# A change to a kernel

A Trainium2 kernel in raw Bass. Each change is traced through the code before it is run; then its result is given, and at the end why.

## The inputs

From the reference program:

~~~python
kernel_name = 'mk_macaron_d1_jaxref_r4_9d5a06'
~~~

The reference program's inputs, by name, type and shape:

~~~text
L0_attn_x: float32 [4, 1024, 256]
L0_attn_lnq_s: float32 [256]
L0_attn_lnq_b: float32 [256]
L0_attn_Wq: float32 [256, 1024]
L0_attn_bq: float32 [1024]
L0_attn_lnk_s: float32 [256]
L0_attn_lnk_b: float32 [256]
L0_attn_Wk: float32 [256, 1024]
L0_attn_bk: float32 [1024]
L0_attn_lnv_s: float32 [256]
L0_attn_lnv_b: float32 [256]
L0_attn_Wv: float32 [256, 1024]
L0_attn_bv: float32 [1024]
L0_attn_Wo: float32 [1024, 256]
L0_attn_bo: float32 [256]
L0_attn_lnm_s: float32 [256]
L0_attn_lnm_b: float32 [256]
L0_attn_W1: float32 [256, 512]
L0_attn_b1: float32 [512]
L0_attn_W2: float32 [512, 256]
L0_attn_b2: float32 [256]
L0_ffn_gate_W: float32 [256, 8]
L0_ffn_W1: float32 [8, 256, 128]
L0_ffn_b1: float32 [8, 128]
L0_ffn_W2: float32 [8, 128, 256]
L0_ffn_b2: float32 [8, 256]
L0_ffn_Ws1: float32 [256, 128]
L0_ffn_bs1: float32 [128]
L0_ffn_Ws2: float32 [128, 256]
L0_ffn_bs2: float32 [256]
L0_ffn_route_scale: float32 []
~~~

## The kernel

This version passes the check below. Parts that the changes do not touch are left out, as marked.

~~~python
from contextlib import ExitStack
import numpy as np
import concourse.bass as bass
from concourse import mybir
F32 = mybir.dt.float32
F32R = mybir.dt.float32r
U32 = mybir.dt.uint32
ALU = mybir.AluOpType
ACT = mybir.ActivationFunctionType
AX = mybir.AxisListType
P = 128
B, S, D = 4, 1024, 256
# ... lines 13 to 19 left out
BT = 512
NT = BT // P
NB = TOK // BT
# ... lines 23 to 48 left out
        self.first = Room(57, 48)
# ... lines 50 to 75 left out
def ffn_phase(nc, turns, tag, src, dst, w, tail):
# ... lines 77 to 87 left out
    if tail:
# ... lines 89 to 100 left out
        kept.update(ident=ident, b2s=b2s, mhalf=mhalf, b1=b1, gwp=gwp, rsc=rsc, iota=iota, ebase=ebase, bias=bias,
                    w1=w1_kept, w2=w2_kept, sel=sel_kept, small=rooms.small.at, last=rooms.kept.at)
# ... lines 103 to 120 left out
        res = m.sb("res", [P, NT, D], room=rooms.tail)
        zz = m.sb("zz", [P, NT, D], room=rooms.tail)
        zn = m.sb("zn", [P, NT, D], room=rooms.tail)
# ... lines 124 to 131 left out
        zrs = m.sb("zrs", [P, NT], room=rooms.small)
        zshift = m.sb("zshift", [P, NT], room=rooms.small)
        HID_BANK, GBC_BANK, ACC_BANK, AUX_BANK = 0, 2, 4, 6
    else:
# ... lines 136 to 143 left out
        res = m.sb("res", [P, NT, D], room=rooms.wide)
# ... lines 145 to 175 left out
    names = ("veps x_in xres bn stats rstd xn xT_ps xT_hi xT_lo logits neg expneg "
             "gate gpad gT_ps gst hid gelu gbc gated h_hi h_lo out res res_out padded "
             "gf gates_out gates_in0 gates_in1")
    if tail:
        names += " gate_in w1_in w2_in gw_hi w_hi rounded gw_lo w_lo b2_stack kept"
        names += " z_veps z_bn z_stats z_rs z_rstd z zn zT_ps zT_hi zT_lo zT_out z_out qkv_in v_in sel_in scaled summed qs qkv_hi qkv_lo qkv_out bias_ps bias"
# ... lines 182 to 195 left out
    STEADY = dict(up_x=0, logits=1, neg=2, choices=3, gates=4, up_gates=6, gf=6, stack=6)
    FIRST = dict(stats=1, norm=2, up_x=3, logits=4, neg=5, choices=7, gates=7, up_gates=8, stack=8) if tail else \
        dict(stats=0, norm=1, up_x=2, logits=3, neg=4, choices=6, gates=7, up_gates=8, stack=8)
# ... lines 199 to 216 left out
    def on_sync(sp):
# ... lines 218 to 258 left out
        def store_rows(i, to):
            sp.wait_ge(s["res"], i * 2 + 2)
            sp.dma_start(to, res[:]).then_inc(s["res_out"], 16)
        def store_z(i, to):
            sp.wait_ge(s["z"], i + 1)
            sp.dma_start(to, zz[:]).then_inc(s["z_out"], 16)
# ... lines 265 to 276 left out
        def body(i, par):
# ... lines 278 to 289 left out
            if has(i, -1):
                sp.wait_ge(s["res"], i * 2)
            if has(i):
                sp.dma_start(xres[:], again).then_inc(s["xres"], 16)
            if has(i, -1):
                store_rows(i - 1, to)
            if has(i, 2):
                sp.wait_ge(s["xn"], i + 2)
                sp.dma_start(xin[:, par], ahead).then_inc(s["x_in"], 16)
            if tail and has(i, -1):
                store_z(i - 1, z_to)
            if has(i, 1) and not (isinstance(i, int) and i == 0):
                gates_across(i, counts)
        def store_qkv(k):
            sp.wait_ge(s["qkv_lo"], (k + 1) * DC)
            sp.dma_start(tail["w_split"][k], qkv_s[:].bitcast(F32)).then_inc(s["qkv_out"], 16)
        if tail:
            first_loads()
        else:
            whole.mlp["sync"](sp, dict(weights=weights_back, second=second_back, rows=rows_ahead))
        body(0, 0)
        if tail:
            store_qkv(0)
            store_qkv(1)
        body(1, 1)
        if tail:
            keep_weights()
        with sp.Fori(0, (NB - 4) // 2) as it:
            body(it * 2 + 2, 0)
            body(it * 2 + 3, 1)
        body(NB - 2, 0)
        if tail:
            store_qkv(2)
        body(NB - 1, 1)
        if not tail:
            store_rows(NB - 1, rows_of(dst, NB - 1))
            sp.wait_ge(s["res_out"], NB * 16 + 16)
            sp.wait_ge(s["w1_back"], 32)
            sp.wait_ge(s["w2_back"], 16)
        return dict(store_zT_ahead=lambda: store_zT(NB - 2, zT_rows(NB - 2)),
                    store_rows=lambda: store_rows(NB - 1, rows_of(dst, NB - 1)),
                    store_z=lambda: store_z(NB - 1, rows_of(tail["z"], NB - 1)),
                    store_zT=lambda: store_zT(NB - 1, zT_rows(NB - 1)))
    def on_scalar(act):
        def normalise(to, x, rstd, shift_, counted, tiles=range(NT)):
            for t in tiles:
# ... lines 336 to 345 stand in the diff
        def qkv_hi(k, c):
            if k == 0 and c == 0:
                act.wait_ge(s["qkv_in"], 64)
                act.wait_ge(s["qs"], 1)
            if k > 0 and c == 0:
                act.wait_ge(s["qkv_out"], k * 16)
            if k == 2 and c == 0:
                act.wait_ge(s["v_in"], 16)
            act.activation(qkv_s[:, c, 0], qkv_in[:, k, c], ACT.Identity, scale=ln[:, k, c, 0:1])\
                .then_inc(s["qkv_hi"], 1)
        def bias_product(k):
            act.wait_ge(s["qkv_lo"], (k + 1) * DC)
            act.activation(qkv_in[:, k, 1], qkv_in[:, k, 1], ACT.Identity, scale=ln[:, k, 1, 1:2]).then_inc(s["scaled"], 1)
        def xt_hi(i, par, ps=aux):
            for c in range(DC):
                act.wait_ge(s["xT_ps"], i * DC + c + 1)
                act.activation(xT[:, par, c, 0], ps[:, c], ACT.Identity).then_inc(s["xT_hi"], 1)
        def gate_copy(i):
            act.wait_ge(s["gT_ps"], i + 1)
            if not on_pe(i - 1):
                act.wait_ge(s["gates_out"], (i - 2) * 16)
            act.activation(gf[EXACT:EXACT + E], up_bank(i - 1)[EXACT:EXACT + E, 0], ACT.Identity).then_inc(s["gf"], 1)
        def zt_hi(i, c, ps):
            act.wait_ge(s["zT_ps"], i * DC + c + 1)
            if c == 0:
                act.wait_ge(s["zT_out"], i * 16 + 16)
            act.activation(zT[:, c, 0], ps, ACT.Identity).then_inc(s["zT_hi"], 1)
        def hi(i, e, first):
            if e >= 3 or not first:
                act.wait_ge(s["out"], i * NE + e - 2)
            if shared(e):
                act.wait_ge(s["gelu"], i * NE + e + 1)
                from_ = act_out
            else:
                act.wait_ge(s["gated"], i * E + e)
                from_ = gated
            act.activation(hp[:, e % 3, 0], from_[:, e % 3], ACT.Identity).then_inc(s["h_hi"], 1)
        def body(i, par, first, last):
            for e in range(NE):
                act.wait_ge(s["hid"], i * NE + e + 1)
                if e >= 3 or not first:
                    act.wait_ge(s["h_lo"], i * NE + e - 2)
                act.activation(act_out[:, e % 3], hid[:, (par + e) % 2], ACT.Gelu,
                               bias=b1[:, weights_of(e):weights_of(e) + 1]).then_inc(s["gelu"], 1)
                if tail or first:
                    if e > 0:
                        hi(i, e - 1, first)
                    elif not first:
                        hi(i - 1, E, False)
                else:
                    if e == 0 and isinstance(i, int) and i == 1:
                        hi(0, E, False)
                    hi(i, e, first)
                if now("up_x", e, first) and not last:
                    xt_hi(i + 1, 1 - par, up_bank(i))
                if now("gf", e, first) and not last:
                    gate_copy(i + 1)
                if e == 4 and tail and not first:
                    z_norm(i - 1)
                if e == 7 and tail and not first:
                    zn_norm(i - 1)
                if e == 8 and tail and not first:
                    for c in range(DC):
                        zt_hi(i - 1, c, aux[:, c])
                if tail and (first or last):
                    for k, c in QKV_AT.get((first, e), ()):
                        qkv_hi(k, c)
                if tail and last and e in PRODUCTS_AT:
                    bias_product(PRODUCTS_AT[e])
        if tail:
            act.sem_inc(s["z_out"], 16)
            act.sem_inc(s["zT_out"], 16)
            act.preload_act_table(ACT.Exp)
            act.wait_ge(s["gate_in"], 64)
            act.activation(gwp[:, :, 0, :], gw_in[:].rearrange("p (c e) -> p c e", c=DC), ACT.Identity)\
                .then_inc(s["gw_hi"], 1)
            act.wait_ge(s["w1_in"], 32)
            act.activation(w1p[:, 0], w1_in[:], ACT.Identity).then_inc(s["w_hi"], 1)
            xt_hi(0, 0)
            act.wait_ge(s["sel_in"], 80)
            act.activation(b2s[:], b2_in[:], ACT.Identity).then_inc(s["rounded"], 1)
            act.activation(sel[:], sel_in[:], ACT.Identity).then_inc(s["rounded"], 1)
            act.wait_ge(s["w2_in"], 16)
            act.activation(w2p[:, 0], w2_in[:], ACT.Identity).then_inc(s["w_hi"], 1)
            act.wait_ge(s["neg"], 1)
            act.activation(nl[:], nl[:], ACT.Exp).then_inc(s["expneg"], 1)
            act.preload_act_table(ACT.Gelu)
        else:
            whole.mlp["scalar"](act, dict(xt_hi=lambda: xt_hi(0, 0)))
            act.preload_act_table(ACT.Gelu)
# ... lines 436 to 442 stand in the diff
            pool.memset(b2_in[:], 0.0)
            pool.memset(mhalf[:], -0.5)
            pool.memset(ebase[:], E_NUM)
        def pad():
            pool.memset(gpad[:], 0.0).then_inc(s["padded"], 1)
            pool.wait_ge(s["padded"], 1)
            pool.memset(gpad[:, :, 2 * E:LOW + E + 1:LOW - E], 1.0).then_inc(s["padded"], 1)
            pool.wait_ge(s["padded"], 2)
        def rstds(stats, ready, rstd, veps, powed, n, minus_mean=None):
            pool.wait_ge(ready, n)
            stand_alone(pool, turns)
            if minus_mean is not None:
                pool.tensor_scalar(minus_mean[:], stats[:, :, 0], -1.0, 0.0, ALU.mult, ALU.add)
            pool.tensor_scalar(rstd[:], stats[:, :, 1], EPS, None, ALU.add).then_inc(veps, 1)
            pool.wait_ge(veps, n)
            pool.tensor_tensor(rstd[:], rstd[:], mhalf[:], ALU.pow).then_inc(powed, 1)
        def x_rstd(i):
            rstds(mv, s["stats"], rs, s["veps"], s["rstd"], i + 1)
        def z_rstds(i, which):
            n = i * 2 + which + 1
            rstds(zmv, s["z_stats"], zrs, s["z_veps"], s["z_rs"], n, zshift)
            pool.wait_ge(s["z_rs"], n)
            pool.tensor_tensor(zshift[:], zshift[:], zrs[:], ALU.mult).then_inc(s["z_rstd"], 1)
        def expneg(i):
            pool.wait_ge(s["neg"], i + 1)
            pool.tensor_tensor(nl[:].rearrange("p t e -> p (t e)"), ebase[:],
                               nl[:].rearrange("p t e -> p (t e)"), ALU.pow).then_inc(s["expneg"], 1)
        def body(i, par, first, last):
            if first:
                x_rstd(1)
            if not last:
                expneg(i + 1)
            if tail and not first:
                z_rstds(i - 1, 0)
                z_rstds(i - 1, 1)
            if has(i, 2):
                x_rstd(i + 2)
        if tail:
            first_fills()
            pad()
            x_rstd(0)
        else:
            whole.mlp["gpsimd"](pool, dict(pad=pad, x_rstd=lambda: x_rstd(0), expneg=lambda: expneg(0)))
        over_blocks(pool, body)
        return dict(z_rstds=lambda which: z_rstds(NB - 1, which))
    def on_vector(dve):
        def norm_stats(x, t6, out, bn, stats, nbn, tiles=range(NT)):
            for t in tiles:
                o = dve.bn_stats(t6[:, t], x[:, t])
            if tiles[-1] < NT - 1:
# ... lines 493 to 587 left out
        def result(i):
# ... lines 589 to 591 left out
            for h in range(2):
                t = slice(2 * h, 2 * h + 2)
                dve.scalar_tensor_tensor(out=res[:, t], in0=acc[:, t], scalar=0.5,
                                         in1=xres[:, t], op0=ALU.mult, op1=ALU.add).then_inc(s["res"], 1)
        def z_stats(i):
            dve.wait_ge(s["res"], i * 2 + 2)
            norm_stats(res, zst6, zmv, s["z_bn"], s["z_stats"], i * 2 + 1)
        def zz_stats(i, tiles=range(NT)):
            dve.wait_ge(s["z"], i + 1)
            norm_stats(zz, zst6, zmv, s["z_bn"], s["z_stats"], i * 2 + 2, tiles)
# ... lines 602 to 614 left out
        def zt_lo(i, c, ps):
# ... lines 616 to 646 left out
        else:
# ... lines 648 to 651 left out
            whole.mlp["vector"](dve, dict(x_stats=lambda: x_stats(0, 0), x_norm=lambda: x_norm(0, 0, True),
                                          xt_lo=lambda: xt_lo(0, 0), neg_logits=lambda: neg_logits(0), gates=gates_ahead))
        def body(i, par, first, last):
            for e in range(NE):
# ... lines 656 to 686 left out
                if tail and not first:
                    if e == 2:
                        z_stats(i - 1)
                    if e == 5:
                        zz_stats(i - 1)
# ... lines 692 to 703 left out
                if tail and not first and e == 8:
                    for c in range(DC):
                        zt_lo(i - 1, c, aux[:, c])
# ... lines 707 to 721 left out
        return dict(z_stats=lambda: z_stats(NB - 1), zz_stats=lambda tiles: zz_stats(NB - 1, tiles),
                    bias=lambda ps: qkv_bias(ps, 2, LATER_BIAS),
                    zt_lo=lambda c, ps: zt_lo(NB - 1, c, ps))
    def on_tensor(pe):
# ... lines 726 to 773 left out
        def second_layer(i, e, par, first):
            if e == 0:
# ... lines 776 to 778 left out
                elif first:
                    pe.wait_ge(s["w2_back"], 16)
                    pe.wait_ge(whole.mlp["res"], NB)
                pe.wait_ge(s["gst"], i + 1)
                for t in range(NT):
                    if not first and t % 2 == 0:
                        pe.wait_ge(s["res"], i * 2 - 1 + t // 2)
# ... lines 786 to 821 left out
        def body(i, par, first, last):
            for e in range(NE):
# ... lines 824 to 851 left out
                if e == 8 and tail and not first:
# ... lines 853 to 856 left out
                    transposes(i - 1, zn, s["zn"], s["zT_ps"])
# ... lines 858 to 866 left out
        else:
            whole.mlp["tensor"](pe, dict(transposes=lambda: transposes(0, xn, s["xn"], s["xT_ps"]), logits=lambda: logits(0, 0)))
# ... lines 869 to 872 left out
        def zT_up(c, ps):
            if c == 0:
                pe.wait_ge(s["zn"], NB)
            for t in range(NT):
                o = pe.transpose(ps[:, t * P:(t + 1) * P], zn[:, t, c * P:(c + 1) * P], ident[:])
            o.then_inc(s["zT_ps"], 1)
        return dict(zT_up=zT_up, bias=later_bias)
    if tail:
        whole.ffn = dict(sync=on_sync, scalar=on_scalar, gpsimd=on_gpsimd, vector=on_vector, tensor=on_tensor)
# ... lines 882 to 897 left out
        @block.tensor
        def _(pe):
            on_tensor(pe)
def attention_phase(nc, turns, tag, w, zT, w_split, bias, att):
    PAIRS = AHD // P
    STEPS = 16
    ITER = 2 * STEPS
    NIT = B * PAIRS // 2
    LAG = 3
    QT = S // P
    NP = 4
    BLOCKS = 8
    whole = WHOLE[-1]
    kept = whole.kept
    f = whole.ffn_sems
    m = Bank(nc, whole.ctx, tag)
    rooms = Rooms()
    rooms.kept.at = kept["last"]
    ident, bsb = kept["ident"], kept["bias"]
    nmax = m.sb("nmax", [P, NP], room=rooms.kept)
    den = m.sb("den", [P, NP], room=rooms.kept)
    rden = m.sb("rden", [P, NP], room=rooms.kept)
    z_s = m.sb("z_s", [P, DC * 2, 2, BT], F32R, room=rooms.loads)
    wqk_s = m.sb("wqk_s", [P, 2, DC, 2, P], F32R, room=rooms.loads)
    wv_s = m.sb("wv_s", [P, DC, 2, 2 * P], F32R, room=rooms.xin)
    staged = m.sb("staged", [P, 2, BT], room=rooms.xin)
    v_s = m.sb("v_s", [P, 2, QT, 4, HD], F32R, room=rooms.second)
    v_b = m.sb("v_b", [P, QT, 4, HD], F32R, room=rooms.second)
    q_s = m.sb("q_s", [P, 2, 2, S], F32R, room=rooms.first)
    k_s = m.sb("k_s", [P, 2, 2, 2, S], F32R, room=rooms.first)
    pT = m.sb("pT", [P, 2, 2, QT, BT], F32R, room=rooms.wide)
    pr = m.sb("pr", [P, NP, S], room=rooms.rows)
    half = m.sb("half", [P, 2, BT], room=rooms.tail)
    ao = m.sb("ao", [P, 2, 2, BT], room=rooms.tail)
    pj = m.ps("pj", [P, BT], 0)
    ov = m.ps("ov", [P, BT], 1)
    tr = m.ps("tr", [P, 2, BT], 2)
    sc = m.ps("sc", [P, 2, S], 4)
    kept.update(last=rooms.kept.at, pj=pj)
    s = {n: m.sem(n) for n in (
        "z_in wqk_in wv_in v_in k_dup sc masked negmax exp rden normed tr tr_hi tr_lo "
        "pj staged head0_hi head1_hi v_hi first_split split pv half ov_read att att_out").split()}
    FIRST = [("K", 0), ("K", 1), ("Q", 0), ("Q", 1), ("V", 0), ("V", 1)]
    AT = {1: ("K", 0), 3: ("K", 1), 5: ("Q", 0), 9: ("Q", 1),
# ... lines 942 to 948 stand in the diff
    AHEAD = len(FIRST) + sum(x is not None for x in PLAN_FIRST) - PER
    PAIR_UP, QUERIES_UP = STEPS, STEPS + 10
    def plan(it):
        return PLAN_FIRST if isinstance(it, int) and it == 0 else PLAN
    def among(pieces, kind):
        return sum(x is not None and (x[0] == "V") == (kind == "V") for x in pieces)
    def before(it, k):
        ahead = len(FIRST) if isinstance(it, int) and it == 0 else it * PER + AHEAD
        return ahead + sum(x is not None for x in plan(it)[:k])
    def alike(it, k, kind):
        if isinstance(it, int) and it == 0:
            return among(FIRST, kind) + among(PLAN_FIRST[:k], kind)
        return it * (4 if kind == "V" else 8) + 4 + among(PLAN[:k], kind)
    def keys_up(it, slot):
        return 1 + next(k for k in range(slot * STEPS, ITER) if plan(it)[k] == ("K", 1))
    def ends(it):
        return isinstance(it, int) and it == NIT - 1
    def slot_of(it, k):
        n = len(FIRST) if isinstance(it, int) and it == 0 else AHEAD
        return (n + sum(x is not None for x in plan(it)[:k])) % 2
    def piece_at(it, k):
        return plan(it)[k] and not (ends(it) and k >= STEPS) and (*plan(it)[k], before(it, k), slot_of(it, k))
    def values_bank(v, last):
        return pj if last and v[2] == -1 else ov
    def over_iterations(eng, body):
        body(0, True, False)
        with eng.Fori(1, NIT - 1) as it:
            body(it, False, False)
        body(NIT - 1, False, False)
        body(NIT, False, True)
    def steps(last):
        return range(LAG + 5 if last else ITER)
    def transposes_at(k, first, last):
        return not (first and k < LAG) and not (last and k >= LAG)
    def values_at(k, first):
        j = k - LAG - 4
        if first and j < 0:
            return None
        block = j // 4
        return (block // 4) % 2, (block // 2) % 2, block, j % 4
    def finished_at(k, first):
        v = values_at(k - 1, first) if k > 0 or not first else None
        return v if v and v[3] == 3 else None
    def bank_of(n, start):
        return ov if start and n % 2 else pj
# ... lines 994 to 997 left out
    def on_sync(sp, ahead):
        rest = whole.ffn["sync"](sp)
# ... lines 1000 to 1044 left out
        rest["store_zT_ahead"]()
        rest["store_rows"]()
        sp.wait_ge(s["first_split"], 4)
        load_wqk(0, 1)
        rest["store_z"]()
# ... lines 1050 to 1052 left out
        def body(it, first, last):
# ... lines 1054 to 1064 left out
            if not ends(it):
# ... lines 1066 to 1068 left out
                if first:
                    rest["store_zT"]()
# ... lines 1071 to 1093 left out
        return slice(head * HD, head * HD + HD)
    def parts_of(kind, part, slot, pair_slot):
        cols = slice(part * BT, part * BT + BT)
        r0, r1 = rows_of_head(0), rows_of_head(1)
        if kind == "Q":
            hi = [q_s[r0, pair_slot, 0, cols], q_s[r1, pair_slot, 1, cols]]
            lo = [q_s[r1, pair_slot, 0, cols], q_s[r0, pair_slot, 1, cols]]
        else:
            hi = [k_s[r0, pair_slot, 0, 0, cols], k_s[r1, pair_slot, 1, 0, cols]]
            lo = [k_s[r0, pair_slot, 0, 1, cols], k_s[r1, pair_slot, 1, 1, cols]]
        return (staged[r0, slot], staged[r1, slot]), hi, lo
    def on_scalar(act, ahead):
        rest = whole.ffn["scalar"](act)
        act.preload_act_table(ACT.Exp)
        def bias_of(rows_, g, col):
            return bsb[rows_, g, col:col + 1] if isinstance(g, int) else bsb[rows_, bass.ds(g, 1), col]
        def stage(kind, n, slot, g, start):
            act.wait_ge(s["pj"], n + 1)
            if not start or n > 5:
                act.wait_ge(s["split"], n - 1)
            elif n >= 2:
                act.wait_ge(s["first_split"], n - 1)
            if kind == "V":
                o = act.activation(staged[:, slot], bank_of(n, start)[:], ACT.Identity)
            else:
                stand_alone(act, turns)
                o = act.activation(staged[:, slot], bank_of(n, start)[:], ACT.Identity,
                                   bias=bias_of(slice(0, P), g, "QK".index(kind)))
            o.then_inc(s["staged"], 1)
        def second_head_hi(kind, part, n):
            _, hi, _ = parts_of(kind, part, n % 2, 0)
            act.activation(hi[1], bank_of(n, True)[rows_of_head(1)], ACT.Identity, bias=bias_of(rows_of_head(1), 0, "QK".index(kind)))\
                .then_inc(s["head1_hi"], 1)
        for n, (kind, part) in enumerate(FIRST):
            stage(kind, n, n % 2, 0, True)
            if kind != "V":
                second_head_hi(kind, part, n)
        def body(it, first, last):
            for k in steps(last):
                tile = it * ITER + k - LAG
                v = finished_at(k, first)
                if v:
                    vslot, vhead, blk, _ = v
                    r = rows_of_head(vhead)
                    n = it * BLOCKS + blk
                    act.wait_ge(s["pv"], n + 1)
                    if blk == 0 and first:
                        act.wait_ge(f["z_out"], NB * 16 + 16)
                    if blk % 4 == 0 and not first:
                        act.wait_ge(s["att_out"], it * 32 + (blk // 4) * 16 - 16)
                    stand_alone(act, turns)
                    g = (2 * it + blk // 4) % PAIRS
                    act.activation(ao[r, vslot, blk % 2], values_bank(v, last)[r], ACT.Identity,
                                   bias=bias_of(r, g, 2))\
                        .then_inc(s["ov_read"], 1)
                if transposes_at(k, first, last):
                    for part in range(2):
                        act.wait_ge(s["tr"], 2 * tile + part + 1)
                        u = (k - LAG) % ITER
                        act.activation(pT[:, (u // 4) % 2, 0, 4 * part:4 * part + 4, (u % 4) * P:(u % 4 + 1) * P],
                                       tr[:, part].rearrange("p (t q) -> p t q", t=4), ACT.Identity)\
                            .then_inc(s["tr_hi"], 1)
                if not last:
                    u = it * ITER + k
                    act.wait_ge(s["negmax"], u + 1)
                    act.activation(pr[:, k % NP], sc[:, k % 2], ACT.Exp, bias=nmax[:, k % NP:k % NP + 1],
                                   accum_out=den[:, k % NP:k % NP + 1]).then_inc(s["exp"], 1)
                    if piece_at(it, k):
                        kind, _, n, slot = piece_at(it, k)
                        if first and k == 4:
                            act.wait_ge(f["bias"], 4)
# ... lines 1165 to 1176 stand in the diff
        def v_parts(slot, t):
            to = (v_s[:, 0] if slot == 0 else v_b[:])[:, 2 * t:2 * t + 2]
            return to[:, :, 0::3], to[:, :, 1:3]
        def values_hi(part, n, slot, nv):
            from_ = staged[:, slot].rearrange("p (t s h f) -> p t s h f", t=2, s=2, h=2)
            pool.wait_ge(s["staged"], n + 1)
            stand_alone(pool, turns)
            for x in range(2):
                o = pool.tensor_scalar(v_parts(x, part)[0], from_[:, :, x], 1.0, 1.0, ALU.mult, ALU.mult)
            o.then_inc(s["v_hi"], 1)
        def values_lo(part, n, slot, nv):
            from_ = staged[:, slot].rearrange("p (t s h f) -> p t s h f", t=2, s=2, h=2)
            pool.wait_ge(s["v_hi"], nv + 1)
            stand_alone(pool, turns)
            for x in range(2):
                hi, lo = v_parts(x, part)
                o = pool.tensor_tensor(lo, from_[:, :, x], hi.bitcast(F32), ALU.subtract)
            o.then_inc(s["split"], 1)
        def heads_hi(kind, part, n, slot, pair_slot, nqk):
            (x0, x1), hi, _ = parts_of(kind, part, slot, pair_slot)
            pool.wait_ge(s["staged"], n + 1)
            stand_alone(pool, turns)
            pool.tensor_scalar(hi[0], x0, 1.0, 1.0, ALU.mult, ALU.mult).then_inc(s["head0_hi"], 1)
            pool.tensor_scalar(hi[1], x1, 1.0, 1.0, ALU.mult, ALU.mult).then_inc(s["head1_hi"], 1)
            pool.wait_ge(s["head1_hi"], nqk + 1)
        def heads_lo(kind, part, n, slot, pair_slot):
            (x0, x1), hi, lo = parts_of(kind, part, slot, pair_slot)
            pool.tensor_tensor(lo[0], x0, hi[0].bitcast(F32), ALU.subtract)
            pool.tensor_tensor(lo[1], x1, hi[1].bitcast(F32), ALU.subtract).then_inc(s["split"], 1)
            pool.wait_ge(s["split"], n + 1)
        for n, (kind, part) in enumerate(FIRST):
            if n == 4:
                pool.wait_ge(s["head0_hi"], 4)
                pool.wait_ge(s["first_split"], 4)
                pool.sem_inc(s["split"], 4)
            if kind == "V":
                values_hi(part, n, n % 2, n - 4)
                values_lo(part, n, n % 2, n - 4)
            else:
                (x0, _), hi, _ = parts_of(kind, part, n % 2, 0)
                pool.wait_ge(s["staged"], n + 1)
                pool.tensor_scalar(hi[0], x0, 1.0, 1.0, ALU.mult, ALU.mult).then_inc(s["head0_hi"], 1)
        def normalise(u, k):
            pool.wait_ge(s["rden"], u + 1)
            stand_alone(pool, turns)
            pool.tensor_scalar(pr[:, k % NP], pr[:, k % NP], rden[:, k % NP:k % NP + 1], 1.0,
                               ALU.mult, ALU.mult).then_inc(s["normed"], 1)
        def lows(it, k):
            if isinstance(it, int) and it >= NIT or not piece_at(it, k):
                return
            kind, part, n, slot = piece_at(it, k)
            if kind == "V":
                values_lo(part, n, slot, alike(it, k, "V"))
            else:
                pool.wait_ge(s["normed"], it * ITER + k + 1)
                heads_lo(kind, part, n, slot, (k // STEPS + 1) % 2)
        def body(it, first, last):
            for k in steps(last):
                if (k > 0 and not last) or (k == 0 and not first):
                    normalise(it * ITER + k - 1, (k - 1) % ITER)
                v = finished_at(k, first)
                if v and v[2] % 4 == 3:
                    pool.wait_ge(s["ov_read"], it * BLOCKS + v[2] + 1)
                    pool.wait_ge(s["half"], it * BLOCKS + v[2] + 1)
                    pool.tensor_tensor(ao[:, v[0]], ao[:, v[0]], half[:], ALU.add).then_inc(s["att"], 1)
                if k > 0 or not first:
                    lows(it, k - 1) if k > 0 else lows(it - 1, ITER - 1)
                if not last and piece_at(it, k):
                    kind, part, n, slot = piece_at(it, k)
                    if kind == "V":
                        values_hi(part, n, slot, alike(it, k, "V"))
# ... lines 1248 to 1255 stand in the diff
    def on_vector(dve, ahead):
        rest = whole.ffn["vector"](dve)
        for n, (kind, part) in enumerate(FIRST):
            if kind != "V":
                xs, hi, lo = parts_of(kind, part, n % 2, 0)
                for x in range(2):
                    dve.wait_ge(s["head%d_hi" % x], n + 1)
                    o = dve.tensor_tensor(lo[x], xs[x], hi[x].bitcast(F32), ALU.subtract)
                o.then_inc(s["first_split"], 1)
        def body(it, first, last):
            for k in steps(last):
                u = it * ITER + k
                v = finished_at(k, first)
                if v:
                    _, vhead, blk, _ = v
                    dve.wait_ge(s["pv"], it * BLOCKS + blk + 1)
                    if blk % 4 == 0 and not (first and blk < 4):
                        dve.wait_ge(s["att"], it * 2 + blk // 4)
                    if blk == 0 and first:
                        dve.wait_ge(f["res_out"], NB * 16 + 16)
                    dve.tensor_copy(half[rows_of_head(vhead), blk % 2], values_bank(v, last)[rows_of_head(1 - vhead)])\
                        .then_inc(s["half"], 1)
                if not last:
                    dve.wait_ge(s["sc"], u + 1)
                    if k % QT == 0:
                        dve.tensor_scalar(sc[0:1, k % 2, S - 1:S], sc[0:1, k % 2, S - 1:S], MASK, None,
                                          ALU.add).then_inc(s["masked"], 1)
                        dve.wait_ge(s["masked"], it * (ITER // QT) + k // QT + 1)
                    dve.tensor_reduce(nmax[:, k % NP:k % NP + 1], sc[:, k % 2], AX.X, ALU.max,
                                      negate=True).then_inc(s["negmax"], 1)
                if (k == 0 and not first) or (k > 0 and not last):
                    j = (k - 1) % NP
                    dve.wait_ge(s["exp"], u)
                    dve.reciprocal(rden[:, j:j + 1], den[:, j:j + 1]).then_inc(s["rden"], 1)
                if transposes_at(k, first, last):
                    t = (k - LAG) % ITER
                    for part in range(2):
                        dve.wait_ge(s["tr_hi"], 2 * (u - LAG) + part + 1)
                        to = pT[:, (t // 4) % 2, :, 4 * part:4 * part + 4, (t % 4) * P:(t % 4 + 1) * P]
                        dve.tensor_tensor(to[:, 1], tr[:, part].rearrange("p (t q) -> p t q", t=4),
                                          to[:, 0].bitcast(F32), ALU.subtract).then_inc(s["tr_lo"], 1)
                if ends(it) and k == STEPS + 6:
                    ahead["b1"]()
                if last and k in (2, 3):
# ... lines 1300 to 1311 stand in the diff
        PARTS = ((0, 0), (0, 1), (1, 0))
        def project(kind, part, n, start, halves=(0, 1)):
            bank = bank_of(n, start)
            if 0 in halves:
                if not start:
                    pe.wait_ge(s["staged"], n)
                elif n >= 2:
                    pe.wait_ge(s["staged"], n - 1)
                    pe.wait_ge(s["head1_hi"], n - 1)
            for h in halves:
                i = 0
                if kind in "QK":
                    for a, b in PARTS:
                        o = pe.matmul(bank[:], wqk_s[:, "QK".index(kind), h, a], z_s[:, h * 2 + b, part],
                                      start=(h == 0 and i == 0), stop=(h == 1 and i == 2), skip_group_check=True)
                        i += 1
                else:
                    col = ((2 * part + h) % NT) * P
                    for c in range(DC):
                        for a, b in PARTS:
                            o = pe.matmul(bank[:, h * 2 * P:(h + 1) * 2 * P],
                                          z_s[:, c * 2 + a, part // 2, col:col + P], wv_s[:, c, b],
                                          start=(i == 0), stop=(i == 5))
                            i += 1
            if 1 in halves:
                o.then_inc(s["pj"], 1)
        def halved(it, k):
            rows_late = isinstance(it, int) and it == 0 and k == STEPS + 1
            return 0 < k < ITER and not piece_at(it, k - 1) and not rows_late
        pe.wait_ge(s["wqk_in"], 32)
        pe.wait_ge(s["z_in"], 32)
        for n, (kind, part) in enumerate(FIRST):
            if n == 4:
                pe.wait_ge(s["wv_in"], 16)
            project(kind, part, n, True)
        def body(it, first, last):
            for k in steps(last):
                u = it * ITER + k
                slot, head, tile = k // STEPS, (k // QT) % 2, k % QT
                if not last:
                    if first and k == 0:
                        for t in range(12):
                            pe.transpose(tr[:, t % 2, 0:P], ident[:], ident[:])
                    if k % STEPS == 0:
                        pe.wait_ge(s["k_dup"], it * 64 + slot * 32 + 64)
# ... lines 1357 to 1360 left out
                        else:
                            pe.wait_ge(s["first_split"], 3)
                            pe.wait_ge(f["res"], NB * 2)
# ... lines 1364 to 1379 left out
                        for j in range(4):
                            o = pe.transpose(tr[:, part, j * P:(j + 1) * P],
                                             pr[:, (k - LAG) % NP, (4 * part + j) * P:(4 * part + j + 1) * P], ident[:])
                        o.then_inc(s["tr"], 1)
                v = values_at(k, first)
                if v and not (last and v[2] >= 0):
                    vslot, vhead, blk, q = v
                    if q == 0:
                        pe.wait_ge(s["tr_lo"], 2 * (u - LAG))
                        if blk == 0 and first:
                            pe.wait_ge(s["split"], before(it, 4))
                            pe.wait_ge(f["bias"], 4)
                        elif blk == 0:
                            pe.wait_ge(s["split"], before(it, 0))
                        if blk == 4:
                            pe.wait_ge(s["v_in"], it * 16 + 16)
                        if not (first and blk == 0) and not last:
                            pe.wait_ge(s["ov_read"], it * BLOCKS + blk)
                            pe.wait_ge(s["half"], it * BLOCKS + blk)
                    for kt in (2 * q, 2 * q + 1):
                        for a in range(2):
                            o = pe.matmul(values_bank(v, last)[:], v_s[:, vslot, kt, 2 * vhead:2 * vhead + 2]
                                          .rearrange("p k f -> p (k f)"), pT[:, blk % 2, a, kt],
                                          start=(kt == 0 and a == 0), stop=(kt == QT - 1 and a == 1))
                    if q == 3:
                        o.then_inc(s["pv"], 1)
                for j in (k, k + 1):
                    if last or j == ITER or not piece_at(it, j) or (j > k and not halved(it, j)):
                        continue
                    kind, part, n, _ = piece_at(it, j)
                    if kind == "K" and part == 0:
                        pe.wait_ge(s["wqk_in"], it * 64 + (j // STEPS) * 32 + 64)
                        if j >= STEPS:
                            pe.wait_ge(s["z_in"], it * 32 + 64)
                    if kind == "V" and part == 0:
                        pe.wait_ge(s["wv_in"], it * 16 + 32)
                    if first and j == STEPS + 1:
                        pe.wait_ge(f["zT_lo"], (NB + 1) * DC)
                    project(kind, part, n, False, (0,) if j > k else (1,) if halved(it, j) else (0, 1))
                if ends(it) and k == STEPS + 4:
                    ahead["b1"](pj)
                if first and k < 4:
                    if k == 0:
                        pe.wait_ge(s["staged"], 6)
# ... lines 1424 to 1434 stand in the diff
def mlp_phase(nc, turns, tag, w, att, z, x1, x2):
    PAIRS = AHD // P
    HP = PAIRS // 2
    HC = MH // P
    PARTS = ((0, 0), (0, 1), (1, 0))
    whole = WHOLE[-1]
    kept = whole.kept
    f, a = whole.ffn_sems, whole.att_sems
    m = Bank(nc, whole.ctx, tag)
    rooms = Rooms()
    rooms.kept.at = kept["last"]
    ident, mhalf = kept["ident"], kept["mhalf"]
    ln = m.sb("ln", [P, DC, 2], room=rooms.kept)
    b1_in = m.sb("b1_in", [P, HC], room=rooms.kept)
    b1 = m.sb("b1", [P, HC], room=rooms.kept)
    st6 = m.sb("st6", [P, NT, 6], room=rooms.kept)
    mv = m.sb("mv", [P, NT, 2], room=rooms.kept)
    rs = m.sb("rs", [P, NT], room=rooms.kept)
    shift = m.sb("shift", [P, NT], room=rooms.kept)
    wo_in = m.sb("wo_in", [P, PAIRS, D], room=rooms.loads)
    w1_in = m.sb("w1_in", [P, DC, MH], room=rooms.loads)
    w2_in = m.sb("w2_in", [P, HC, D], room=rooms.loads)
    rooms.loads.skip(2)
    bo = m.sb("bo", [P, D], room=rooms.loads)
    b2 = m.sb("b2", [P, D], room=rooms.loads)
    w1 = m.sb("w1", [P, 2, DC, MH], F32R, room=rooms.first)
    xin = m.sb("xin", [P, 2, NT, D], room=rooms.first)
    wo = m.sb("wo", [P, 2, PAIRS, D], F32R, room=rooms.first)
    att0_hi = m.sb("att0_hi", [P, PAIRS, BT], F32R, room=rooms.first)
    att0_lo = m.sb("att0_lo", [P, PAIRS, BT], F32R, room=rooms.rows)
    att1_hi = m.sb("att1_hi", [P, PAIRS, BT], F32R, room=rooms.wide)
    att1_lo = m.sb("att1_lo", [P, PAIRS, BT], F32R, room=rooms.wide)
    att_s = ((att0_hi, att0_lo), (att1_hi, att1_lo))
    hid_s = m.sb("hid_s", [P, HC, 2, BT], F32R, room=rooms.wide)
    act_out = m.sb("act_out", [P, HC, BT], room=rooms.wide)
    hT = m.sb("hT", [P, DC, 2, BT], F32R, room=rooms.wide)
    in0 = m.sb("in0", [P, HP, BT], room=rooms.xin)
    in1 = m.sb("in1", [P, HP, BT], room=rooms.second)
    att_in = (in0, in1)
    h = m.sb("h", [P, NT, D], room=rooms.second)
    hn = m.sb("hn", [P, NT, D], room=rooms.second)
    w2 = m.sb("w2", [P, 2, HC, D], F32R, room=rooms.second)
    res = m.sb("res", [P, NT, D], room=rooms.tail)
    rooms.tail.skip(8)
# ... lines 1479 to 1483 left out
    s = {n: m.sem(n) for n in (
        "w_in w_hi w_ready b1_ps att_in0 att_in1 att_hi att_lo z_in x_in zb x_b proj h bn stats "
        "veps rstd hn hT_ps hT_hi hT_lo hid gelu hid_hi hid_lo acc x_h res res_out").split()}
# ... lines 1487 to 1496 left out
    def on_sync(sp, ahead):
# ... lines 1498 to 1525 left out
        whole.att["sync"](sp, dict(loads=first_loads, values=second_loads, rows=row_loads))
# ... lines 1527 to 1531 left out
        def body(i, par):
# ... lines 1533 to 1548 left out
            if has(i, -1):
                sp.wait_ge(s["res"], i)
                sp.dma_start(to, res[:]).then_inc(s["res_out"], 16)
# ... lines 1552 to 1559 left out
    def on_scalar(act, ahead):
# ... lines 1561 to 1583 left out
        whole.att["scalar"](act, dict(att_hi=lambda half: att_hi(0, 0, half)))
# ... lines 1585 to 1613 left out
    def on_gpsimd(pool, ahead):
# ... lines 1615 to 1657 left out
        whole.att["gpsimd"](pool, dict(weights=weights))
# ... lines 1659 to 1682 left out
    def on_vector(dve, ahead):
# ... lines 1684 to 1697 left out
        def first_bias():
            dve.wait_ge(s["b1_ps"], 1)
            dve.tensor_tensor(b1[:], kept["pj"][:, 0:HC], b1_in[:], ALU.add)
        whole.att["vector"](dve, dict(b1=first_bias, att_lo=lambda half: att_lo(0, 0, half)))
# ... lines 1702 to 1704 left out
        def body(i, par):
# ... lines 1706 to 1740 left out
            if has(i, -1):
# ... lines 1742 to 1744 left out
                dve.tensor_tensor(res[:], acc[:], xin[:, 1 - par], ALU.add).then_inc(s["res"], 1)
# ... lines 1746 to 1748 left out
    def on_tensor(pe, ahead):
        def project(i, par, tiles):
            for t in tiles:
# ... lines 1752 to 1764 left out
        whole.att["tensor"](pe, dict(b1=first_bias))
# ... lines 1766 to 1773 left out
        def body(i, par):
# ... lines 1775 to 1778 left out
            if has(i, -1):
                if not has(i):
                    pe.wait_ge(s["res"], i - 1)
# ... lines 1782 to 1817 left out
    whole.mlp = dict(sync=on_sync, scalar=on_scalar, gpsimd=on_gpsimd, vector=on_vector, tensor=on_tensor, res=s["res"])
# ... lines 1819 to 1874 left out
~~~

## The check

Each version is built for the chip and then run in the instruction-level simulator with its race detector on. The run must end, and the outputs must be finite and agree with the reference within bounds. A version can fail by a data race, a semaphore race, a deadlock, NaN or inf, wrong values, a read of memory that it has not written, or a refusal by the build. The simulator fills memory that was never written with NaN and refuses most reads of bytes that still belong to an earlier tile. The race detector takes semaphore waits and drains, with what follows from them, as order. Queue order serves between TensorE's matmuls and transposes, except in the row-tile case below; on another engine it does not order a compute instruction's write after an earlier compute instruction's read, whatever the distance. It also counts as data races, when nothing orders them, two engines on one PSUM bank and 32-partition quadrant, reads included; two matmuls from different row tiles of one tiling mode into one bank and quadrant; and two Pool instructions in which different Q7 cores both read or both write the same 16 partitions, the cores being counted from each operand's start partition. A wait on an engine's compute instruction covers its earlier compute instructions. Most reads of SBUF or PSUM bytes last written under another tensor's name are refused, padding included.

## Change 1, to the kernel above

~~~diff
--- before.py
+++ after.py
@@ -336,10 +336,10 @@
                 o = act.activation(to[:, t], x[:, t], ACT.Identity, bias=shift_[:, t:t + 1], scale=rstd[:, t:t + 1])
             if tiles[-1] == NT - 1:
                 o.then_inc(counted, 1)
-        def z_norm(i):
+        def z_norm(i, tiles=range(NT)):
             act.wait_ge(s["z_rstd"], i * 2 + 1)
             act.wait_ge(s["z_out"], i * 16 + 16)
-            normalise(zz, res, zrs, zshift, s["z"])
+            normalise(zz, res, zrs, zshift, s["z"], tiles)
         def zn_norm(i, tiles=range(NT)):
             act.wait_ge(s["z_rstd"], i * 2 + 2)
             normalise(zn, zz, zrs, zshift, s["zn"], tiles)
@@ -436,7 +436,7 @@
         over_blocks(act, body)
         if tail:
             hi(NB - 1, E, False)
-        return dict(z_norm=lambda: z_norm(NB - 1), zn_norm=lambda tiles: zn_norm(NB - 1, tiles),
+        return dict(z_norm=lambda tiles: z_norm(NB - 1, tiles), zn_norm=lambda tiles: zn_norm(NB - 1, tiles),
                     zt_hi=lambda c, ps: zt_hi(NB - 1, c, ps))
     def on_gpsimd(pool):
         def first_fills():
@@ -942,7 +942,10 @@
           STEPS + 1: ("K", 0), STEPS + 3: ("K", 1), STEPS + 5: ("Q", 0), STEPS + 7: ("V", 0),
           STEPS + 9: ("Q", 1), STEPS + 11: ("V", 1), STEPS + 13: ("V", 2), STEPS + 15: ("V", 3)}
     AT_FIRST = {0: ("V", 2), 1: ("V", 3), 4: ("K", 0), 6: ("K", 1), 8: ("Q", 0), 10: ("Q", 1)}
-    ZT_UP = (13, 14)
+    Z_NORM = {3: range(0, 2), 5: range(2, 4)}
+    ZZ_STATS = {6: range(0, 2), 7: range(2, 4)}
+    ZN_NORM = {9: range(0, 2), 10: range(2, 4)}
+    ZT_UP = {12: 0, 14: 1}
     PLAN = [AT.get(k) for k in range(ITER)]
     PLAN_FIRST = [AT_FIRST.get(k) if k < STEPS else AT.get(k) for k in range(ITER)]
     PER = sum(x is not None for x in PLAN)
@@ -1165,12 +1168,12 @@
                         stage(kind, n, slot, (2 * it + 1 + k // STEPS) % PAIRS, False)
                 if last and k in (2, 3):
                     ahead["att_hi"](k - 2)
-                if first and k == 2:
-                    rest["z_norm"]()
-                if first and k in (7, 9):
-                    rest["zn_norm"](range(k - 7, k - 5))
+                if first and k in Z_NORM:
+                    rest["z_norm"](Z_NORM[k])
+                if first and k in ZN_NORM:
+                    rest["zn_norm"](ZN_NORM[k])
                 if first and k in ZT_UP:
-                    rest["zt_hi"](k - ZT_UP[0], pj[:])
+                    rest["zt_hi"](ZT_UP[k], pj[:])
         over_iterations(act, body)
     def on_gpsimd(pool, ahead):
         rest = whole.ffn["gpsimd"](pool)
@@ -1248,8 +1251,8 @@
                     else:
                         pool.wait_ge(s["normed"], it * ITER + k)
                         heads_hi(kind, part, n, slot, (k // STEPS + 1) % 2, alike(it, k, kind))
-                if first and k in (1, 6):
-                    rest["z_rstds"](k // 6)
+                if first and k in (1, 7):
+                    rest["z_rstds"](k // 7)
                 if ends(it) and k >= STEPS:
                     ahead["weights"](k - STEPS)
         over_iterations(pool, body)
@@ -1300,12 +1303,12 @@
                     ahead["att_lo"](k - 2)
                 if first and k == 1:
                     rest["z_stats"]()
-                if first and k in (5, 6):
-                    rest["zz_stats"](range(2 * k - 10, 2 * k - 8))
+                if first and k in ZZ_STATS:
+                    rest["zz_stats"](ZZ_STATS[k])
                 if first and k == 3:
                     rest["bias"](ov)
-                if first and k in ZT_UP:
-                    rest["zt_lo"](k - ZT_UP[0], pj[:])
+                if first and k - 1 in ZT_UP:
+                    rest["zt_lo"](ZT_UP[k - 1], pj[:])
         over_iterations(dve, body)
     def on_tensor(pe, ahead):
         rest = whole.ffn["tensor"](pe)
@@ -1424,11 +1427,11 @@
                         pe.wait_ge(s["head1_hi"], 4)
                     rest["bias"](k, 4, ov)
                 if first and k in ZT_UP:
-                    if k == ZT_UP[0]:
+                    if ZT_UP[k] == 0:
                         pe.wait_ge(s["staged"], before(it, k))
                     else:
                         pe.wait_ge(f["zT_lo"], NB * DC + 1)
-                    rest["zT_up"](k - ZT_UP[0], pj[:])
+                    rest["zT_up"](ZT_UP[k], pj[:])
         over_iterations(pe, body)
     whole.att = dict(sync=on_sync, scalar=on_scalar, gpsimd=on_gpsimd, vector=on_vector, tensor=on_tensor)
     whole.att_sems = s
~~~

### Trace

1. The diff, hunk by hunk.
- `z_norm(i, tiles)`: ACT, `zz` from `res`, can run on part of the tiles; increments `z` only with the last tile.
- `z_norm` in the returned dict now takes `tiles`.
- Tables: `Z_NORM` {3, 5}, `ZZ_STATS` {6, 7}, `ZN_NORM` {9, 10}, `ZT_UP` {12: 0, 14: 1}.
- ACT: `z_norm` moves from k=2 to 3 and 5, `zn_norm` from 7 and 9 to 9 and 10, `zt_hi` from 13 and 14 to 12 and 14, PSUM `pj`.
- Pool: the second `z_rstds` moves from k=6 to 7.
- DVE: `zz_stats` from 5 and 6 to 6 and 7; `zt_lo` at 13 and 15.
- PE: `zT_up` at 12 and 14.

2. Does the split `z_norm` count correctly? `normalise` has `if tiles[-1] == NT - 1: o.then_inc(counted, 1)`. With NT = 4, range(0,2) ends in 1 and gives no increment; range(2,4) ends in 3 and gives one. `z` reaches NB at k=5. A wait on an engine's compute instruction covers its earlier compute instructions, so `dve.wait_ge(s["z"], NB)` in `zz_stats` at k=6 covers tiles 0 and 1 too.

3. Can `zrs` and `zshift` be overwritten early? Pool's second `z_rstds` waits `z_stats`, whose second increment comes from `zz_stats(2..3)` at DVE k=7, behind the wait on `z`. Both ACT halves have read `zrs` and `zshift` by then. `zmv` is rewritten by DVE behind the same `z`, which follows `z_rstd` and so Pool's first reads.

4. Do these waits make a cycle? Pool k=7 waits DVE k=7. DVE k=7 waits `tr_hi` of tile 4, from ACT k=7, which needs PE's transposes of tile 4 and so `normed` 5, from Pool k=5. ACT's k=9 `zn_norm` needs Pool k=7. No link goes forward. On SP, `store_z` waits `z`, now later; `load_wqk(0, 1)` is issued before it, and PE needs that at k=3 for the first half of piece 4. The lines 1050-1064 are left out, but PE's `k_dup` wait of 64 at k=0 also preceded the old `z_norm` at k=2.

5. Bank `pj`. PE at k=12 waits `staged` >= `before(0, 12)` = 6 + 6 = 12. Piece n=11 (k=10) gives staged 12, so its read is finished. No piece stands at 11 to 16, and `halved(0, 17)` is false by `rows_late`, so nobody else writes `pj` in the gap. ACT k=12 copies c=0 after `zT_ps`; DVE k=13 does `zt_lo(0)`; PE k=14 waits `zT_lo` NB*DC+1, the constant formerly used before c=1. ACT k=14 and DVE k=15 follow, and PE k=17 waits (NB+1)*DC. The `zt_lo` body is left out; its calls keep order 0, 1.

6. Is `zn` complete at PE k=12? `zT_up` has `pe.wait_ge(s["zn"], NB)`, incremented at ACT k=10. ACT k=10 does not need PE k=12, so the wait ends.

7. Who reuses the tail room? `res`, `zz`, `zn` take 4 KiB each per partition; `half` [2, 512] is 4 KiB and `ao` [2, 2, 512] is 8 KiB. The waits on `res_out` before `half` and on `z_out` before `ao` agree with `half` over `res` and `ao[:, 0]` over `zz`. So `ao[:, 0, 0]` (512 floats) lies on `zz` tiles 0 and 1, `ao[:, 0, 1]` on tiles 2 and 3.

8. First write to `ao`: `finished_at(11, True)` gives `values_at(10)`, j = 3, block 0, q = 3. ACT at k=11 writes `ao[0:64, 0, 0]`, first thing in the step. The last readers of those bytes are `zn_norm(range(0, 2))`, now ACT at the end of k=9; formerly k=7. Both accesses are on ACT, and queue order there does not order a write after an earlier read. What else orders them?

9. The waits of that write are `pv` >= 1 and `z_out` >= NB*16+16. `z_out` comes from `store_z`, which waits only `z`: before `zn_norm`. `pv` 1 comes from PE k=10. PE's visible and evident needs by then are:
- reuse of `tr` for tile 7, so `tr_lo` 14 and hence `tr_hi` 14, incremented by ACT at k=9 before `zn_norm`;
- `normed` 8, from Pool k=8;
- `sc` slot 0 free, so exp 9, from ACT k=8;
- `staged` 11 for the first half of n=11, from ACT k=8.
None is an ACT increment after the k=9 `zn_norm`. The exact score and transpose waits are in lines left out.

10. Could ACT's own waits at k=10 close it? `tr` 15 and 16 come from PE's transposes of tile 7, as above. `negmax` 11 is issued by DVE before its wait on tile 7's `tr_hi`. `pj` 12 needs `staged` 11. `split` 10 is piece n=9. `z_rstd` precedes `zn_norm`. Increments after the read (`tr_hi` 15 and 16, exp 11, `staged` 12, `zn`) are not yet waited on by anything ACT waits for before k=11.

11. At the old placement, `tr_hi` 14 at ACT k=9 came after the k=7 read, and `tr_lo`, PE and `pv` carried it back. That chain is what the move loses. Tiles 2 and 3, read at k=10, are overwritten at k=15 after `pv` 2 from PE k=14, which follows ACT k=13's `tr_hi`; those stay ordered.

12. `stand_alone(act, turns)` stands before the write, and before the Q stage at k=10. Its body is left out. A drain there would order the read. It also stands in `values_lo` straight after a wait on `v_hi`, where for the first pieces a drain would add nothing, so its purpose cannot be read off; no order is counted from it.

13. Weighing: the counts, `pj`, statistics and progress close. One fault is found: ACT's write of `ao[0:64, 0, 0]` at k=11 after its `zn_norm` read of `zz` tiles 0 and 1 at k=9, with no printed wait linking them. The forecast is a data race, uncertain because `stand_alone` may drain.

Verdict before the run: it fails with a data race (chance of passing: 42 in 100).

### Result

The version failed with a data race.

~~~text
RaceCondition: Single-core race (core 0)
WRITE(a_ao_117) without proper synchronization with prior op READ(f_zz_77) which is Activation instruction #295, but this WRITE is only synchronized with Activation instructions through #293.
Prior Instruction I-1518 : ACT Activation wait:S[f_z_rstd]>=16 out=[dt.float32@f_zn_78_set:[[1024, 128], [1, 256]]] in=[dt.float32@f_zz_77_set:[[1024, 128], [1, 256]], dt.float32@f_zshift_88_set:[[4, 128], [1, 1]], dt.float32@f_zrs_87_set:[[4, 128], [1, 1]], 0] func=ActivationFunctionType.Identity 
Current Instruction I-1536 : ACT Activation out=[dt.float32@a_ao_117_set:[[2048, 64], [1, 512]]] in=[dt.float32@a_ov_set:[[512, 64], [1, 512]], dt.float32@f_bias_57_set+2:[[24, 64], [1, 1]], 1, 0] func=ActivationFunctionType.Identity  update:S[a_ov_read]++1
~~~

## Trying a fix

Steps 8 and 13 name it: the WRITE of `a_ao_117` is I-1536 at k=11, the READ of `f_zz_77` is Activation #295 (I-1518), and order reaches only #293. The write needs a wait on `zn`, ACT's count after its last `zz` read.

~~~diff
--- before.py
+++ after.py
@@ -1143,4 +1143,5 @@
                     if blk == 0 and first:
                         act.wait_ge(f["z_out"], NB * 16 + 16)
+                        act.wait_ge(f["zn"], NB)
                     if blk % 4 == 0 and not first:
                         act.wait_ge(s["att_out"], it * 32 + (blk // 4) * 16 - 16)
~~~

The last `zn_norm` instruction at k=10 raises `zn` to NB, the count `zT_up` already uses, and a wait on it covers ACT's earlier reads, so all four `zz` tiles are finished before `ao` is written. The signal stands earlier in ACT's own queue, so no cycle arises. The remaining risk is a later fault in the moved `pj` transposes or in left-out lines; the printed waits there close. Chance of passing: 88 in 100.

The patched version passed the check.

The run confirms that the added wait cures the fault; the patched version was not run on a chip. It orders slightly more than block 0 needs: `zn` counts only after tiles 2 and 3, so the write now also waits for the `zn_norm` of k=10, whose bytes block 0 does not write. All the moves of the change stay. The forecast's remark on later faults leaned partly on left-out lines; the pass met none.

## Why change 1 failed

The rule is the check's statement: queue order on ACT does not order a write after an earlier read. Before the change, step 11's chain through `tr_hi` 14 supplied the order.

On a chip, harm is unlikely (not run): the Trainium skill's ScalarE page gives about 93 ns of overlap between neighbouring ACTIVATEs and its TensorE page a strict FIFO queue, and at least six ACTIVATEs lie between.

The trace in hindsight. Steps 8, 9 and 11 decided it and hold: the write at k=11, its waits, and the lost link through `tr_hi` 14. Recounted, tile 6 gives 2*6+2 = 14 at ACT k=9, and the exp of k=9 stands between that copy and the moved read.

Step 12 left `stand_alone` open because its body is left out; the result settles that neither the call at k=10 nor the one before the write orders this pair for the checker. Step 9 rested partly on inferred needs of PE, since the transpose and score waits are left out; the message agrees with that inference. Steps 3 to 6 are supported by the patched version's pass, as far as the check goes.

To carry over. When a read is moved later, find the first later write to each of its bytes, under any tensor name and on any engine, and check that a semaphore wait or a drain still puts the write after the read. Between two ScalarE instructions, queue order alone does not count for this check.
